# A change to a kernel

A Trainium2 kernel in raw Bass. Each change is traced through the code before it is run; then its result is given, and at the end why.

## The inputs

From the reference program:

~~~python
kernel_name = 'mk_macaron_d1_jaxref_r8_190ac3'
~~~

The reference program's inputs, by name, type and shape:

~~~text
L0_attn_queries: float32 [16, 256, 128]
L0_attn_keys: float32 [1, 512, 128]
L0_attn_values: float32 [1, 512, 128]
L0_attn_Wq_w: float32 [128, 128]
L0_attn_Wq_b: float32 [128]
L0_attn_Wk_w: float32 [128, 128]
L0_attn_Wk_b: float32 [128]
L0_attn_Wv_w: float32 [128, 128]
L0_attn_Wv_b: float32 [128]
L0_ffn_ln_scale: float32 [128]
L0_ffn_ln_bias: float32 [128]
L0_ffn_gate_w: float32 [8, 128]
L0_ffn_Wg: float32 [8, 128, 256]
L0_ffn_Wu: float32 [8, 128, 256]
L0_ffn_Wd: float32 [8, 256, 128]
L0_ffn_sWg: float32 [128, 256]
L0_ffn_sWu: float32 [128, 256]
L0_ffn_sWd: float32 [256, 128]
~~~

## The kernel

This version passes the check below. Parts that the changes do not touch are left out, as marked.

~~~python
from contextlib import ExitStack
import numpy as np
import concourse.bass as bass
from concourse import mybir
F32 = mybir.dt.float32
F32R = mybir.dt.float32r
ALU = mybir.AluOpType
ACT = mybir.ActivationFunctionType
AX = mybir.AxisListType
P = 128
NB, S, H = 16, 256, 128
KEYS, NH, DH = 512, 16, 8
NE, TOPK, INTER = 8, 2, 256
LN_EPS, TOPK_EPS = 1e-5, 1e-5
GT = 4
GTOK = GT * P
NG = NB * S // GTOK
EXP = NE + 1
STEPS = 2 * EXP
KB = KEYS // P
HI, HJ = 4, 4
WCOLS = 2 * INTER + 2 * H
LAG = 3
PRE = 6
RAW = 3
QROWS = 96
LN_VAR = 7
RT, RT_SILU = 27, 7
RING_KINDS = ("S", "PROJ", "YT", "MT")
IN_G, IN_C, IN_K = 4 * 16, 3 * 16, 8 * 16
POOL_SETS = 8
NUM_MOVES, DEN_MOVES = 16 * 8, 16 * 4
def build(nc, d):
    with ExitStack() as ctx:
        def sb(name, shape, dt=F32):
            return ctx.enter_context(nc.sbuf_tensor(name, shape, dt))
        def sem(name):
            return ctx.enter_context(nc.semaphore(name))
        psum = ctx.enter_context(nc.psum_tensor("psum", [P, 8, 512], F32))
# ... lines 40 to 65 left out
        ones = sb("ones", [P, P])
        lower = sb("lower", [P, NE, NE])
        expert_ind = sb("expert_ind", [P, NE])
        expert_sel = sb("expert_sel", [P, NE, P], F32R)
# ... lines 70 to 80 left out
        silu = sb("silu", [P, 2, GTOK])
# ... lines 82 to 91 left out
        bk = sb("bk", [QROWS, HI])
        bv = sb("bv", [P, H])
        head_ind = sb("head_ind", [P, HJ])
        q_stack = sb("q_stack", [P, HI, GTOK], F32R)
        k_parts = q_stack
# ... lines 97 to 101 left out
        k_fp, keysT, valuesT = probs[0:QROWS, 0, :, :], probs[:, 1, 0, :], probs[:, 1, 1, :]
# ... lines 103 to 107 left out
        in_g, in_c, in_k = sem("in_gates"), sem("in_consts"), sem("in_attention")
        in_x = [sem(f"in_x{g}") for g in range(NG)]
        in_w = [sem(f"in_w{r}") for r in range(RAW)]
        gates_scaled, ones_set, pool_set, sel_set = sem("gates_scaled"), sem("ones_set"), sem("pool_set"), sem("sel_set")
# ... lines 112 to 114 left out
        k_ready, k_rounded, k_split, k_stacked = sem("k_ready"), sem("k_rounded"), sem("k_split"), sem("k_stacked")
        wq_rounded, wq_split, v_ready, v_padded, sums_read = (sem("wq_rounded"), sem("wq_split"), sem("v_ready"),
                                                              sem("v_padded"), sem("sums_read"))
# ... lines 118 to 136 left out
        G_BANK, U_BANK, BC_BANK, OUT_BANK, Z_BANK, R_BANK = (0, 1), (2, 3), 4, 5, 6, 7
        S_BANK, ACC_BANK, M_BANK = (0, 2), 4, (6, 7, 5)
        GS_BANK = 5
        def bank(b, rows=P):
            return psum[0:rows, b, :]
        def of_group(buf, g):
            return buf[:, bass.ds(g, 1), :].rearrange("p a n -> p (a n)")
        block = ctx.enter_context(nc.Block())
        def ffn_windows(eng, window, ph):
            window(0, 0, PRE, False)
            if ph == 0:
                window(0, PRE, PRE + STEPS, False)
            with eng.Fori(1 - ph, NG - 1) as g:
                window(g, PRE, PRE + STEPS, False)
            window(NG - 1, PRE, STEPS, True)
        def is_first(g):
            return isinstance(g, int) and g == 0
        def expert_at(k):
            return RAW - 1 if k == 0 else RAW + k // 2 if k % 2 == 1 and k < 2 * (EXP - RAW) else None
        def group_step(g, k):
            return (g + 1, k - STEPS) if k >= STEPS else (g, k)
        AT_STATS, AT_VAR, AT_SHIFT, AT_STATS2, AT_VAR2 = 12, 14, 16, 19, 21
        AT_NORM, AT_COPY, AT_ROUTE_SILU = 16, 19, 28
        AT_RSTD, AT_TURN, AT_SPLIT, AT_RSTD2, AT_LOGITS = 7, 9, 10, 11, 11
        AT_ROUTE, ROUTE_PARTS = 24, 14
        AT_ROUTE_TURN, AT_ROUTE_COPY = 19, 20
        AT_KEYS, AT_VALUES, AT_PARTS = 11, 15, 18
        AT_OUT, AT_OUT_TURN, AT_UPDATE = STEPS + LAG, STEPS + LAG + 1, STEPS + LAG + 2
        AV_LAG = 2
        AT_RECIP, AT_POST = 3, 8
        FIRST, PER_GROUP = HI * KB, HI * KB
        def att_events(k, end):
            dg, r = divmod(k, HI * KB)
            i, kb = divmod(r, KB)
            u = HI * dg + i
            ahead = u + (2 if kb == KB - 1 else 1)
            m = [] if ahead >= HI * end else [("M", ahead, (kb + 1) % GT, j) for j in range(HJ)]
            out = m[:2]
            if dg + 1 < end:
                norm = {0: ("LNS", 0), 1: ("LNS", 1), 2: ("LNS", 2), 3: ("LNS", 3), 5: ("LNN", 0), 6: ("LNN", 1), 7: ("YT", 0), 8: ("YT", 1)}
                out += [(name, dg + 1, part) for name, part in [norm[r]]] if r in norm else []
            if kb == (1 if i == HI - 2 else 0) and u + 2 < HI * end:
                out += [("PROJ", u + 2)]
            out += [("AV", k - AV_LAG)]
# ... lines 181 to 190 left out
        def number(events, start):
            out = []
            for ev in events:
                out.append((*ev, start) if ev[0] in RING_KINDS or ev[0] == "SA" else ev)
                start += ev[0] in RING_KINDS
            return out
        EARLY_USES = 4
# ... lines 198 to 201 left out
        EARLY_MAXIMA = 2 * (STEPS + 2 - 11)
# ... lines 203 to 212 left out
        RING = sum(e[0] in RING_KINDS for e in middle)
# ... lines 214 to 219 left out
        RING_END = sum(e[0] in RING_KINDS for e in final)
        assert RING % 2 == 0
        def ring_uses(events):
            mt, sc = {}, {}
            for ev in opening + (events if events is not opening else []):
                if ev[0] == "MT":
                    mt[ev[1]] = ev[-1]
                if ev[0] == "S" and ev[3] == 1:
                    sc[ev[1] * KB + ev[2]] = ev[-1]
            return mt, sc
        def ring_bank(use):
            if use < EARLY_USES - RING0:
                return (Z_BANK, R_BANK)[(RING0 + use) % 2]
            return S_BANK[(RING0 + use) % 2]
        def m_bank(r, first):
            def of(r):
                if first and r < EARLY_MAXIMA:
                    return M_BANK[r % 2]
                return M_BANK[1 if r % 64 == 63 else r % 64 % 3]
            return of(r), next((q for q in range(r - 1, -1, -1) if of(q) == of(r)), None)
        def att_windows(eng, window):
            window(0, opening)
            with eng.Fori(0, NG - 2) as g:
                window(g, middle)
            window(NG - 2, final)
        def load_expert(eng, e):
            if e >= RAW:
                eng.wait_ge(w_split, e - RAW + 1)
            wg, wu, wd = (d["sWg"], d["sWu"], d["sWd"]) if e == 0 else (d["Wg"][e - 1], d["Wu"][e - 1], d["Wd"][e - 1])
            r = e % RAW
            eng.dma_start(w_raw[:, r, 0:INTER], wg).then_inc(in_w[r], 16)
            eng.dma_start(w_raw[:, r, INTER:2 * INTER], wu).then_inc(in_w[r], 16)
            eng.dma_start(w_raw[:, r, 2 * INTER:].rearrange("p (i n) -> p i n", i=2),
                          wd.rearrange("(i p) n -> p i n", i=2)).then_inc(in_w[r], 16)
        @block.sync
        def _(sp):
            def load_x(g):
                sp.dma_start(x[:, g, :].rearrange("p (b n) -> p b n", b=2),
                             d["x"][2 * g:2 * g + 2].rearrange("b (p t) f -> p b (t f)", t=2)).then_inc(in_x[g], 16)
            def load(to, of, done):
                sp.dma_start(to, d[of]).then_inc(done, 16)
            load_x(0)
            for to, of in ((ident[:], "c_ident"), (gate_t[:], "gate_t"), (ln_scale[:], "ln_scale"), (ln_bias[:], "ln_bias")):
                load(to, of, in_g)
            load(expert_ind[:], "c_expert", in_c)
            load(lower[:].rearrange("p e f -> p (e f)"), "c_lower", in_c)
            load_expert(sp, 1)
            load(head_ind[:], "c_head", in_c)
            load_expert(sp, 2)
            for to, of in ((wk[:].rearrange("p i c -> p (i c)"), "wk"), (keysT, "keysT"), (wvT[:], "wvT"), (valuesT, "valuesT"),
                           (wq_raw.rearrange("p i c -> p (i c)"), "wq"), (bq[:], "bq"), (bk[:], "bk"), (bv[:], "bv")):
                load(to, of, in_k)
            load_x(1)
            for e in range(RAW, EXP):
                load_expert(sp, e)
            for g in range(2, NG):
                load_x(g)
            half = 2 * DH
            def place(g):
                sp.wait_ge(x_attended, g)
                for n, of in ((0, acc_a), (1, acc_b)):
                    sp.wait_ge(acc_copied, 2 * g + (n + 1))
                    for i in range(2):
# ... lines 283 to 291 left out
                for j in range(HJ):
                    sp.dma_start(rden[32 * j:32 * j + 32, :],
                                 d["recip"][:, j, :].unsqueeze(1).broadcast_to([HI, DH, GTOK])).then_inc(rden_placed, 16)
            with sp.Fori(0, NG) as g:
                place(g)
# ... lines 297 to 303 left out
        def _(pe):
            mm = nc.tensor.matmul
            def three(out, w, wl, m, ml, start, stop):
                mm(out, w, m, start=start, stop=False)
                mm(out, w, ml, start=False, stop=False)
                return mm(out, wl, m, start=False, stop=stop)
            def turn(out, in_):
                return nc.tensor.transpose(out, in_, ident[:])
            pe.wait_ge(in_g, IN_G)
            pe.wait_ge(ones_set, 1)
            pe.wait_ge(gates_scaled, 2)
            mm(psum[:, GS_BANK, 0:2 * NE], ones[:], gate_s[:].rearrange("p a e -> p (a e)"),
               start=True, stop=True).then_inc(gates_summed, 1)
            def ffn(ph):
                base, groups = ph * NG * STEPS, ph * NG
                def prep_z(g):
                    pe.wait_ge(ln_done, g + 2 * groups + 1)
                    if not is_first(g):
                        pe.wait_ge(x_updated, g + groups - 1)
                    for t in range(GT):
                        last = turn(psum[:, Z_BANK, t * P:(t + 1) * P], z[:, t, :])
                    last.then_inc(z_turned, 1)
                def prep_logits(g):
                    pe.wait_ge(z_copied, g + groups + 1)
                    pe.wait_ge(route_copied, g + groups)
                    for t in range(GT):
                        last = mm(psum[:, R_BANK, t * NE:(t + 1) * NE], zT[:, t * P:(t + 1) * P], gate_s[:, 0, :],
                                  start=True, stop=True)
                    last.then_inc(logits_ready, 1)
                def turn_route(g):
                    pe.wait_ge(rt_step, g * RT + (groups * RT + RT))
                    for t in range(GT):
                        last = turn(psum[:, R_BANK, t * P:(t + 1) * P], route[:, t, :].bitcast(F32))
                    last.then_inc(route_turned, 1)
                def project_keys(i):
                    pe.wait_ge(in_k, IN_K)
                    if i == 0:
                        pe.wait_ge(z_copied, 2)
                    else:
                        pe.wait_ge(k_ready, 2 * i)
                    mm(bank(Z_BANK, QROWS), wk[:, i, :], keysT, start=True, stop=True).then_inc(k_projected, 1)
                def project_values():
                    pe.wait_ge(k_ready, 2 * HI)
                    for kb in range(KB):
                        last = mm(psum[:, Z_BANK, kb * H:(kb + 1) * H], valuesT[:, kb * P:(kb + 1) * P], wvT[:],
                                  start=True, stop=True)
                    last.then_inc(v_projected, 1)
# ... lines 351 to 369 left out
                def down(g, s):
                    n = g * STEPS + (s + base)
                    e, i = divmod(s, 2)
                    pe.wait_ge(lo_ready, n + 1)
                    if s == 0:
                        pe.wait_ge(out_copied, g + groups)
                    if ph == 1 and is_first(g) and s == 0:
                        pe.wait_ge(acc_copied, 2 * NG)
                    c = 2 * INTER + i * H
                    three(bank(OUT_BANK), w_hi[:, e, c:c + H], w_lo[:, e, c:c + H], h_hi[:, s % LAG, :],
                          h_lo[:, s % LAG, :], s == 0, s == STEPS - 1).then_inc(down_done, 1)
                def broadcast(g, s):
                    e = s // 2 - 1
                    if ph == 0 and e == 0:
                        pe.wait_ge(sel_set, 1)
                    if e == 0:
                        pe.wait_ge(route_copied, g + groups + 1)
                    pe.wait_ge(h_ready, g * (2 * NE) + (groups * 2 * NE + 2 * e))
                    mm(bank(BC_BANK), expert_sel[:, e, :], of_group(route_T, g % 2),
                       start=True, stop=True).then_inc(bc_ready, 1)
                def finish(g, last_group):
                    pe.wait_ge(out_copied, g + groups + 1)
                    if last_group:
                        pe.wait_ge(h_ready, (groups + NG) * 2 * NE)
                    else:
                        pe.wait_ge(z_copied, g + groups + 2)
                    if ph == 0 and is_first(g):
                        pe.wait_ge(v_ready, 1)
                    for t in range(GT):
                        last = turn(psum[:, BC_BANK if last_group else Z_BANK, t * P:(t + 1) * P], out_T[:, t * P:(t + 1) * P])
                    last.then_inc(out_turned, 1)
                def window(g, k0, k1, last):
                    for k in range(k0, k1):
# ... lines 403 to 405 left out
                            down(*group_step(g, k - LAG))
                        if ph == 0 and k == 2:
                            turn_route(g)
                        if s >= 2 and s % 2 == 0:
                            broadcast(gg, s)
                        if not last:
                            if k == AT_TURN:
                                prep_z(g + 1)
                            if k == AT_LOGITS:
                                prep_logits(g + 1)
                            if k == AT_ROUTE_TURN:
                                turn_route(g + 1)
                            if k == AT_OUT_TURN:
                                finish(g, False)
                        if ph == 0 and is_first(g):
                            if AT_KEYS <= k < AT_KEYS + HI:
                                project_keys(k - AT_KEYS)
                            if k == AT_VALUES:
                                project_values()
                        if last and ph == 0:
                            attend(0, beside.get(k, []))
                    if last:
                        for k in range(STEPS, STEPS + LAG):
                            down(g, k - LAG)
                            if ph == 0:
                                attend(0, beside.get(k, []))
                        finish(g, True)
                def run():
                    if ph == 1:
                        pe.wait_ge(s_freed, RING * (NG - 2) + RING0 + RING_END)
                    ffn_windows(pe, window, ph)
                return {"turn": lambda: prep_z(0), "logits": lambda: prep_logits(0), "turn_route": lambda: turn_route(0), "run": run}
            first, second = ffn(0), ffn(1)
            def attend(g0, events):
                mt_use, s_use = ring_uses(events)
                def claim(use):
                    if use >= 2 - RING0:
                        pe.wait_ge(s_freed, g0 * RING + (RING0 + use - 1))
                    return ring_bank(use)
                for ev in events:
                    kind, use = ev[0], ev[-1]
# ... lines 447 to 518 left out
            first["logits"]()
            pe.wait_ge(sums_read, 1)
            first["run"]()
            att_windows(pe, attend)
            second["run"]()
        @block.scalar
        def _(act):
# ... lines 526 to 528 left out
            def round_expert(e):
                act.wait_ge(in_w[e % RAW], 48 * (e // RAW + 1))
                nc.scalar.copy(w_hi[:, e, :], w_raw[:, e % RAW, :]).then_inc(w_rounded, 1)
            def normalise(g, half):
                for t in (2 * half, 2 * half + 1):
                    last = nc.scalar.activation(z[:, t, :], of_group(x, g)[:, t * H:(t + 1) * H], ACT.Identity,
                                                bias=shift[:, t:t + 1], scale=rstd[:, t:t + 1])
                if half == 1:
                    last.then_inc(ln_done, 1)
            def ffn(ph):
                base, groups = ph * NG * STEPS, ph * NG
                def norm(g, half):
                    act.wait_ge(ln_shift, g + (2 * groups + 1))
                    act.wait_ge(z_turned, g + groups)
                    act.wait_ge(ln_var2, g * LN_VAR + groups * LN_VAR)
                    if ph == 1:
                        act.wait_ge(y_added, NG)
                    normalise(g, half)
                def copy_z(g, part):
                    act.wait_ge(z_turned, g + groups + 1)
                    if part == 0:
                        nc.scalar.copy(of_group(zT_hi, g % 2), bank(Z_BANK)).then_inc(z_rounded, 1)
                        return
                    act.wait_ge(z_split, g + groups)
                    act.wait_ge(logits_ready, g + groups)
                    if ph == 1:
                        act.wait_ge(y_split, 2 * NG)
                    nc.scalar.copy(zT[:], bank(Z_BANK)).then_inc(z_copied, 1)
                def route_silu(g, func=ACT.Silu):
                    act.wait_ge(rt_step, g * RT + (groups * RT + RT_SILU))
                    nc.scalar.activation(r_silu[:], r_c[:], func).then_inc(rt_silu, 1)
                def prepare(g, place):
                    if place - AT_NORM in (0, 1):
                        norm(g, place - AT_NORM)
                    if place - AT_COPY in (0, 1):
                        copy_z(g, place - AT_COPY)
                    if place == AT_ROUTE_SILU:
                        route_silu(g)
                def stack_keys(n):
                    if n < HI * HJ:
                        i, j = divmod(n, HJ)
                        nc.scalar.activation(k_stack[:, i, j, :], k_parts[:, i, :].bitcast(F32), ACT.Copy,
                                             scale=head_ind[:, j:j + 1]).then_inc(k_stacked, 1)
                def copy_route(g):
                    act.wait_ge(route_turned, g + groups + 1)
                    nc.scalar.copy(of_group(route_T, g % 2), bank(R_BANK)).then_inc(route_copied, 1)
                def copy_out(g):
                    act.wait_ge(down_done, g * STEPS + (base + STEPS))
                    act.wait_ge(out_turned, g + groups)
                    nc.scalar.copy(out_T[:], bank(OUT_BANK)).then_inc(out_copied, 1)
                def gates(g, s):
                    n = g * STEPS + (s + base)
                    act.wait_ge(gate_ready, n + 1)
                    if not (ph == 0 and is_first(g) and s < 2):
                        act.wait_ge(up_used, n - 1)
                    nc.scalar.activation(silu[:, s % 2, :], bank(G_BANK[s % 2]), ACT.Silu).then_inc(silu_ready, 1)
                def round_h(g, s):
                    n = g * STEPS + (s + base)
                    if s < 2:
                        act.wait_ge(up_used, n + 1)
                    else:
                        act.wait_ge(h_ready, g * (2 * NE) + (groups * 2 * NE + s - 1))
                    if not (ph == 0 and is_first(g) and s < LAG):
                        act.wait_ge(down_done, n - (LAG - 1))
                    nc.scalar.copy(h_hi[:, s % LAG, :], h[:, s % LAG, :]).then_inc(hi_ready, 1)
                def window(g, k0, k1, last):
                    for k in range(k0, k1):
                        if last and ph == 0:
                            attend(0, beside.get(k - 1, []))
                            if k == PRE:
                                act.wait_ge(k_split, HI + 1)
                                act.wait_ge(in_c, IN_C)
                        if k == AT_OUT:
                            copy_out(g)
                        if not last and k == AT_ROUTE_COPY:
                            copy_route(g + 1)
                        gates(*group_step(g, k))
                        if last and ph == 0:
                            stack_keys(2 * (k - PRE))
                        if not last:
                            prepare(g + 1, 2 * k)
                        if ph == 0 and k == 0:
                            route_silu(g)
                        if k >= 1:
                            round_h(*group_step(g, k - 1))
                        if last and ph == 0:
                            stack_keys(2 * (k - PRE) + 1)
                        if ph == 0 and k == 2:
                            copy_route(g)
                        if ph == 0 and is_first(g):
                            if expert_at(k) is not None:
                                round_expert(expert_at(k))
                            if 0 <= k - AT_KEYS - 1 < HI:
                                i = k - AT_KEYS - 1
                                act.wait_ge(in_k, IN_K)
                                act.wait_ge(k_projected, i + 1)
                                act.wait_ge(k_split, 1)
                                nc.scalar.activation(k_fp[:, i, :], bank(Z_BANK, QROWS), ACT.Relu,
                                                     bias=bk[:, i:i + 1]).then_inc(k_ready, 1)
                                nc.scalar.activation(k_parts[0:QROWS, i, :], bank(Z_BANK, QROWS), ACT.Relu,
                                                     bias=bk[:, i:i + 1]).then_inc(k_ready, 1)
                            if k == AT_VALUES + 3:
                                act.wait_ge(v_ready, 1)
                                act.wait_ge(pool_set, POOL_SETS)
                                v_heads = v_fp.rearrange("p k (j i c) -> p k i j c", i=HI, j=HJ)
                                for i in range(HI):
                                    c = DH * (i % 2)
                                    nc.scalar.activation(v_pad[:, :, i, :, c:c + DH], v_heads[:, :, i, :, :],
                                                         ACT.Relu).then_inc(v_padded, 1)
                        if not last:
                            prepare(g + 1, 2 * k + 1)
                    if last:
                        round_h(g, STEPS - 1)
                        copy_out(g)
                def open_norm():
                    for half in range(2):
                        norm(0, half)
                def open_copy():
                    for part in range(2):
                        copy_z(0, part)
                return {"norm": open_norm, "copy": open_copy, "exp": lambda: route_silu(0, ACT.Exp), "copy_route": lambda: copy_route(0), "run": lambda: ffn_windows(act, window, ph)}
            first, second = ffn(0), ffn(1)
            def attend(g0, events):
                for ev in events:
                    kind, use = ev[0], ev[-1]
                    if kind == "NEXT" and ev[1] in second:
                        second[ev[1]]()
                    if kind in RING_KINDS:
                        act.wait_ge(s_filled, g0 * RING + (RING0 + use + 1))
                        b = ring_bank(use)
                    if kind == "LNN":
                        g = g0 + ev[1]
                        if ev[2] == 0:
                            act.wait_ge(ln_shift, g + (NG + 1))
                            act.wait_ge(y_added, g)
                        normalise(g, ev[2])
                    elif kind == "S":
                        _, u, kb, jp, _ = ev
                        k = u * KB + kb
                        if k >= 2 and jp == 0:
                            act.wait_ge(av_done, g0 * 16 + (k - 1))
                        nc.scalar.activation(probs[:, kb % 2, 2 * jp:2 * jp + 2, :], psum[:, b:b + 2, :], ACT.Exp,
                                             scale=float(DH) ** -0.5).then_inc(s_freed, 1)
                    elif kind == "PROJ":
                        u = ev[1]
                        if u >= 2:
                            act.wait_ge(q_ready, g0 * HI + (u - 1))
                        if is_first(g0) and u < HI:
                            act.wait_ge(k_stacked, HJ * (u + 1))
                        nc.scalar.activation(q_stack[0:QROWS, u % HI, :], bank(b, QROWS), ACT.Relu,
                                             bias=bq[:, u % HI:u % HI + 1]).then_inc(q_rounded, 1)
                        nc.scalar.activation(q_fp[:, u % 2, :], psum[0:32, b, :], ACT.Relu,
                                             bias=bq[0:32, u % HI:u % HI + 1]).then_inc(s_freed, 1)
                    elif kind == "YT":
                        _, dg, half, _ = ev
                        act.wait_ge(y_split, g0 * 2 + 2 * dg)
                        cols = slice(2 * half * P, 2 * (half + 1) * P)
                        nc.scalar.copy(yT_hi[:, cols], psum[:, b, 0:2 * P]).then_inc(y_rounded, 1)
                        nc.scalar.copy(zT[:, cols], psum[:, b, 0:2 * P]).then_inc(s_freed, 1)
                    elif kind == "MT":
                        nc.scalar.copy(q_stack[QROWS:P, ev[1] % HI, :], psum[QROWS:P, b, :]).then_inc(s_freed, 1)
                    elif kind == "EVAC":
                        n = ev[1]
                        act.wait_ge(av_done, g0 * 16 + 8 * (n + 1))
                        act.wait_ge(num_placed, g0 * NUM_MOVES + NUM_MOVES * (n // 2))
                        act.wait_ge(den_placed, g0 * DEN_MOVES + DEN_MOVES * (n // 2))
                        nc.scalar.copy(acc_b if n % 2 else acc_a, bank(ACC_BANK)).then_inc(acc_copied, 1)
            first["norm"]()
            round_expert(0)
            first["copy"]()
            round_expert(1)
            first["run"]()
            att_windows(act, attend)
            second["run"]()
        @block.vector
        def _(dve):
            tt, ts = nc.vector.tensor_tensor, nc.vector.tensor_scalar
            stt, cp = nc.vector.scalar_tensor_tensor, nc.vector.tensor_copy
            def spread(v, n):
                return v.unsqueeze(2).broadcast_to([P, GT, n])
            nc.vector.memset(ones[:], 1.0).then_inc(ones_set, 1)
            def moments(rows, stat_sem, tiles=range(GT)):
                for t in tiles:
                    nc.vector.bn_stats(stats[:, t, :], rows[:, t * H:(t + 1) * H]).then_inc(stat_sem, 1)
            def variance_part(n, stat_sem, var_sem, mean_out, part):
                mean_e, mean_o, m2_e, m2_o = (stats[:, :, c] for c in (1, 4, 2, 5))
                total, apart, apart2, m2, var = (ln_tmp[:, c, :] for c in range(5))
                if part == 0:
# ... lines 717 to 720 left out
                    dve.wait_ge(var_sem, n * LN_VAR + 3)
                    ts(mean_out[:], total, 0.5, None, ALU.mult).then_inc(var_sem, 1)
                    stt(out=apart2, in0=apart, scalar=0.25, in1=apart, op0=ALU.mult, op1=ALU.mult).then_inc(var_sem, 1)
                    ts(var, m2, 1.0 / H, LN_EPS, ALU.mult, ALU.add).then_inc(var_sem, 1)
                else:
                    dve.wait_ge(var_sem, n * LN_VAR + 6)
                    tt(var_eps[:], var, apart2, ALU.add).then_inc(var_sem, 1)
            def shift_of(n):
                dve.wait_ge(ln_rstd, n + 1)
                stt(out=shift[:], in0=mean[:], scalar=-1.0, in1=rstd[:], op0=ALU.mult, op1=ALU.mult).then_inc(ln_shift, 1)
            def ffn(ph):
                base, groups = ph * NG * STEPS, ph * NG
                def prep_stats(g, half):
                    if ph == 0 and isinstance(g, int) and half == 0:
                        dve.wait_ge(in_x[g], 16)
                    if ph == 1 and half == 0:
                        dve.wait_ge(x_attended, g + 1)
                    moments(of_group(x, g), ln_stat, (2 * half, 2 * half + 1))
                def prep_var(g, part):
                    variance_part(g + 2 * groups, ln_stat, ln_var, mean, part)
                def prep_shift(g):
                    shift_of(g + 2 * groups)
                def prep_stats2(g, half):
                    dve.wait_ge(ln_done, g + (2 * groups + 1))
                    moments(z[:].rearrange("p t f -> p (t f)"), ln_stat2, (2 * half, 2 * half + 1))
                def prep_var2(g, part):
                    variance_part(g + groups, ln_stat2, ln_var2, mean2, part)
                def prep_route(g, part, by_exp=False):
                    n = g + groups
                    def done(ins):
                        ins.then_inc(rt_step, 1)
                    def after(step):
                        dve.wait_ge(rt_step, n * RT + step)
# ... lines 754 to 832 left out
                def prepare(g, place):
                    if place - AT_STATS in (0, 1):
                        prep_stats(g, place - AT_STATS)
                    if place - AT_VAR in (0, 1):
                        prep_var(g, place - AT_VAR)
                    if place == AT_SHIFT:
                        prep_shift(g)
                    if place - AT_STATS2 in (0, 1):
                        prep_stats2(g, place - AT_STATS2)
                    if place - AT_VAR2 in (0, 1):
                        prep_var2(g, place - AT_VAR2)
                    if 0 <= place - AT_ROUTE < ROUTE_PARTS:
                        prep_route(g, place - AT_ROUTE)
                def product(g, s, between):
                    n = g * STEPS + (s + base)
                    dve.wait_ge(up_ready, n + 1)
                    dve.wait_ge(silu_ready, n + 1)
                    if not (ph == 0 and is_first(g) and s < LAG):
                        dve.wait_ge(lo_ready, n - (LAG - 1))
                    if s < 2:
                        tt(h[:, s % LAG, :], silu[:, s % 2, :], bank(U_BANK[s % 2]), ALU.mult).then_inc(up_used, 1)
                        between()
                    else:
                        dve.wait_ge(h_ready, g * (2 * NE) + (groups * 2 * NE + s - 2))
                        tt(act_up[:], silu[:, s % 2, :], bank(U_BANK[s % 2]), ALU.mult).then_inc(up_used, 1)
                        between()
                        dve.wait_ge(bc_ready, g * NE + (groups * NE + s // 2))
                        dve.wait_ge(up_used, n + 1)
                        tt(h[:, s % LAG, :], act_up[:], bank(BC_BANK), ALU.mult).then_inc(h_ready, 1)
                def update(g, last_group):
                    dve.wait_ge(out_turned, g + groups + 1)
                    stt(out=of_group(x, g), in0=bank(BC_BANK if last_group else Z_BANK), scalar=0.5, in1=of_group(x, g),
                        op0=ALU.mult, op1=ALU.add).then_inc(x_updated, 1)
                def window(g, k0, k1, last):
                    for k in range(k0, k1):
                        if last and ph == 0:
                            attend(0, beside.get(k - 1, []))
                        def between():
                            if not last:
                                prepare(g + 1, 2 * k)
                        product(*group_step(g, k), between)
                        if not last:
                            prepare(g + 1, 2 * k + 1)
                        if ph == 0 and k < 2:
                            for part in range(4 + 5 * k, 9 + 5 * k):
                                prep_route(g, part)
                        if ph == 0 and is_first(g):
                            if expert_at(k) is not None:
                                split_expert(expert_at(k))
                            if k == AT_VALUES + 2:
                                add_bias()
                            if 0 <= k - AT_PARTS < HI:
                                split_keys(k - AT_PARTS)
                            if k == AT_PARTS + HI:
                                split_queries()
                            if k == PRE + STEPS - 1:
                                for x_g in range(2, NG):
                                    dve.wait_ge(in_x[x_g], 16)
                        if ph == 1 and k == 2:
                            reciprocals(NG - 1)
                        if not last:
                            if k == AT_UPDATE:
                                update(g, False)
                    if last:
                        if ph == 0:
                            for k in range(STEPS - 1, STEPS + LAG):
                                attend(0, beside.get(k, []))
                        update(g, True)
                def open_route():
                    for part in range(ROUTE_PARTS if ph == 1 else 4):
                        prep_route(0, part, ph == 1)
                def open_stats():
                    for part in range(2):
                        prep_stats(0, part)
                    for part in range(2):
                        prep_var(0, part)
                def open_stats2():
                    for part in range(2):
                        prep_stats2(0, part)
                    for part in range(2):
                        prep_var2(0, part)
                return {"stats": open_stats, "norm": lambda: prep_shift(0), "stats2": open_stats2, "route": open_route, "run": lambda: ffn_windows(dve, window, ph)}
            first, second = ffn(0), ffn(1)
            def split_expert(e):
                dve.wait_ge(w_rounded, e + 1)
                tt(w_lo[:, e, :], w_raw[:, e % RAW, :], w_hi[:, e, :].bitcast(F32), ALU.subtract).then_inc(w_split, 1)
            def split_keys(i):
                dve.wait_ge(k_ready, 2 * i + 2)
                tt(k_parts[32:64, i, :], k_fp[32:64, i, :], k_parts[32:64, i, :].bitcast(F32), ALU.subtract).then_inc(k_split, 1)
            def add_bias():
                dve.wait_ge(in_k, IN_K)
                dve.wait_ge(v_projected, 1)
                tt(v_fp, bank(Z_BANK).rearrange("p (k c) -> p k c", k=KB), bv[:].unsqueeze(1).broadcast_to([P, KB, H]),
                   ALU.add).then_inc(v_ready, 1)
            def split_queries():
                cp(wq_hi[:], wq_raw).then_inc(wq_rounded, 1)
                dve.wait_ge(wq_rounded, 1)
                tt(wq_lo[:], wq_raw, wq_hi[:].bitcast(F32), ALU.subtract).then_inc(wq_split, 1)
            def reciprocals(g):
                dve.wait_ge(den_placed, g * DEN_MOVES + DEN_MOVES)
                nc.vector.reciprocal(den_c[:], den_c[:]).then_inc(recip_done, 1)
            first["stats"]()
            dve.wait_ge(in_g, IN_G)
            ts(gate_s[:, 0, :], gate_t[:], ln_scale[:], None, ALU.mult).then_inc(gates_scaled, 1)
            ts(gate_s[:, 1, :], gate_t[:], ln_bias[:], None, ALU.mult).then_inc(gates_scaled, 1)
            first["norm"]()
            split_expert(0)
            dve.wait_ge(gates_summed, 1)
            cp(gate_sum[:].rearrange("p a e -> p (a e)"), psum[:, GS_BANK, 0:2 * NE]).then_inc(sums_read, 1)
            first["stats2"]()
            dve.wait_ge(in_c, IN_C)
            for e in range(NE):
                last = ts(expert_sel[:, e, :], ones[:], expert_ind[:, e:e + 1], None, ALU.mult)
            last.then_inc(sel_set, 1)
            dve.wait_ge(sums_read, 1)
            first["route"]()
            split_expert(1)
            def attend(g0, events):
                mt_use, _ = ring_uses(events)
                for ev in events:
                    kind = ev[0]
                    if kind == "NEXT" and ev[1] in second:
                        second[ev[1]]()
                    if kind == "M":
                        _, u, qt, j = ev
                        r = 16 * u + 4 * qt + j
                        dve.wait_ge(m_filled, g0 * 64 + (r + 1))
                        b, _ = m_bank(r, is_first(g0))
                        nc.vector.tensor_reduce(neg_max[:, u % 2, qt, j:j + 1], bank(b), AX.X, ALU.max,
                                                negate=True).then_inc(m_freed, 1)
                        if qt == GT - 1 and j == HJ - 1:
                            dve.wait_ge(m_freed, g0 * 64 + 16 * (u + 1))
                            if u >= 1:
                                dve.wait_ge(s_filled, g0 * RING + (RING0 + mt_use[u - 1] + 1))
                            cp(max_stage[:, :, QROWS:QROWS + HJ], neg_max[:, u % 2]).then_inc(max_hi, 1)
                            dve.wait_ge(max_hi, g0 * HI + (u + 1))
                            tt(max_stage[:, :, QROWS + HJ:QROWS + 2 * HJ], neg_max[:, u % 2],
                               max_stage[:, :, QROWS:QROWS + HJ].bitcast(F32), ALU.subtract).then_inc(max_lo, 1)
                    elif kind == "LNS":
                        _, dg, part = ev
                        if part < 2:
                            moments(of_group(x, g0 + dg), ln_stat, (2 * part, 2 * part + 1))
                        else:
                            variance_part(g0 + (dg + NG), ln_stat, ln_var, mean, part - 2)
                    elif kind == "LNN" and ev[2] == 0:
                        shift_of(g0 + (ev[1] + NG))
                    elif kind == "RECIP":
                        reciprocals(g0 + ev[1])
# ... lines 981 to 984 left out
        def _(pool):
            nc.gpsimd.memset(minus_half[:], -0.5).then_inc(pool_set, 1)
            nc.gpsimd.memset(route[:].bitcast(F32), 0.0).then_inc(pool_set, 1)
            nc.gpsimd.memset(max_stage[:].bitcast(F32), 0.0).then_inc(pool_set, 1)
            nc.gpsimd.memset(v_pad[:], 0.0).then_inc(pool_set, 1)
            pool.wait_ge(pool_set, 4)
            for i in range(HI):
                c = 2 * DH + DH * (i % 2)
                nc.gpsimd.memset(v_pad[:, :, i, :, c:c + DH], 1.0).then_inc(pool_set, 1)
            pool.wait_ge(pool_set, POOL_SETS)
            def inverse_root(n, var_sem, out, out_sem):
                pool.wait_ge(var_sem, n * LN_VAR + LN_VAR)
                nc.gpsimd.tensor_tensor(out[:], var_eps[:], minus_half[:], ALU.pow).then_inc(out_sem, 1)
            def ffn(ph):
                base, groups = ph * NG * STEPS, ph * NG
                def prep_stats(g):
                    inverse_root(g + 2 * groups, ln_var, rstd, ln_rstd)
                def prep_norm(g):
                    inverse_root(g + groups, ln_var2, rstd2, ln_rstd2)
                def prep_split(g):
                    pool.wait_ge(z_rounded, g + groups + 1)
                    pool.wait_ge(z_copied, g + groups + 1)
                    nc.gpsimd.tensor_tensor(of_group(zT_lo, g % 2), zT[:], of_group(zT_hi, g % 2).bitcast(F32),
                                            ALU.subtract).then_inc(z_split, 1)
                def split_h(g, s):
                    n = g * STEPS + (s + base)
                    pool.wait_ge(hi_ready, n + 1)
                    nc.gpsimd.tensor_tensor(h_lo[:, s % LAG, :], h[:, s % LAG, :], h_hi[:, s % LAG, :].bitcast(F32),
                                            ALU.subtract).then_inc(lo_ready, 1)
                def window(g, k0, k1, last):
                    for k in range(k0, k1):
                        if last and ph == 0:
                            attend(0, beside.get(k - 1, []))
                        if k >= 1:
                            split_h(*group_step(g, k - 1))
                        if not last:
                            if k == AT_RSTD:
                                prep_stats(g + 1)
                            if k == AT_SPLIT:
                                prep_split(g + 1)
                            if k == AT_RSTD2:
                                prep_norm(g + 1)
                        if ph == 1 and k == PRE - 1:
                            post(NG - 1)
                    if last:
                        split_h(g, STEPS - 1)
                return {"stats": lambda: prep_stats(0), "stats2": lambda: prep_norm(0), "split": lambda: prep_split(0),
                        "run": lambda: ffn_windows(pool, window, ph)}
            first, second = ffn(0), ffn(1)
            def attend(g0, events):
                for ev in events:
                    kind, use = ev[0], ev[-1]
                    if kind == "NEXT" and ev[1] in second:
                        second[ev[1]]()
                    if kind == "POST":
                        post(g0 + ev[1])
                    elif kind == "LNS" and ev[2] == 3:
                        inverse_root(g0 + (ev[1] + NG), ln_var, rstd, ln_rstd)
                    elif kind == "PROJ":
                        u = ev[1]
                        i = u % HI
                        pool.wait_ge(s_freed, g0 * RING + (RING0 + use + 1))
                        pool.wait_ge(q_rounded, g0 * HI + (u + 1))
                        nc.gpsimd.tensor_tensor(q_stack[0:32, i, :], q_fp[:, u % 2, :],
                                                q_stack[0:32, i, :].bitcast(F32), ALU.subtract).then_inc(q_ready, 1)
                    elif kind == "YT":
                        g, half = g0 + ev[1], ev[2]
                        cols = slice(2 * half * P, 2 * (half + 1) * P)
                        pool.wait_ge(s_freed, g0 * RING + (RING0 + use + 1))
                        pool.wait_ge(y_rounded, 2 * g + (half + 1))
                        nc.gpsimd.tensor_tensor(yT_lo[:, cols], zT[:, cols], yT_hi[:, cols].bitcast(F32),
                                                ALU.subtract).then_inc(y_split, 1)
                        if half == 1:
                            nc.gpsimd.tensor_tensor(of_group(x, g), of_group(x, g), z[:].rearrange("p t f -> p (t f)"),
                                                    ALU.add).then_inc(y_added, 1)
            def post(g):
                pool.wait_ge(rden_placed, g * (16 * HJ) + 16 * HJ)
                pool.wait_ge(num_placed, g * NUM_MOVES + NUM_MOVES)
                nc.gpsimd.tensor_tensor(num, num, rden, ALU.mult).then_inc(att_done, 1)
                pool.wait_ge(att_done, g + 1)
                pool.wait_ge(y_added, g + 1)
                for t in range(2):
                    xs = of_group(x, g).rearrange("p (b k t) -> p b k t", b=2, t=2)[:, :, :, t]
                    last = nc.gpsimd.tensor_tensor(xs, xs, num.rearrange("p (b t k) -> p b t k", b=2, t=2)[:, :, t, :], ALU.add)
                last.then_inc(x_attended, 1)
            first["stats"]()
            first["stats2"]()
            first["split"]()
            nc.gpsimd.memset(k_parts[:].bitcast(F32), 1.0).then_inc(k_split, 1)
            first["run"]()
            att_windows(pool, attend)
            second["run"]()
def kernel(L0_attn_queries, L0_attn_keys, L0_attn_values, L0_attn_Wq_w, L0_attn_Wq_b, L0_attn_Wk_w, L0_attn_Wk_b,
           L0_attn_Wv_w, L0_attn_Wv_b, L0_ffn_ln_scale, L0_ffn_ln_bias, L0_ffn_gate_w, L0_ffn_Wg, L0_ffn_Wu, L0_ffn_Wd,
           L0_ffn_sWg, L0_ffn_sWu, L0_ffn_sWd):
    import concourse.bacc as bacc
    from concourse.bass_utils import run_bass_kernel_spmd
    f32 = np.float32
    def arr(a):
        return np.ascontiguousarray(np.asarray(a))
    def stack_weights(w):
        w = arr(w).T.reshape(H, HJ, HI, DH).transpose(0, 2, 1, 3).reshape(H, HI, 1, HJ * DH)
        return np.ascontiguousarray(np.repeat(w, 3, axis=2).reshape(H, HI * QROWS))
    def stack_bias(b):
        b = arr(b).reshape(HJ, HI, DH).transpose(0, 2, 1).reshape(HJ * DH, HI)
        return np.ascontiguousarray(np.tile(b, (3, 1)))
    p = np.arange(P)
    copies = p[:, None] < QROWS
    head = np.where(copies, (p[:, None] % 32) // DH == np.arange(HJ), (p[:, None] - QROWS) % HJ == np.arange(HJ))
    head = head & (p[:, None] < QROWS + 2 * HJ)
    expert = (p[:, None] == np.arange(NE)) | (p[:, None] == 32 + np.arange(NE))
    lower = np.arange(NE)[None, :] < np.arange(NE)[:, None]
    arrays = {
# ... lines 1098 to 1100 left out
        "bv": np.ascontiguousarray(np.tile(arr(L0_attn_Wv_b)[None, :], (P, 1))),
# ... lines 1102 to 1108 left out
    d = {n: nc.dram_tensor(f"in_{n}", a.shape, mybir.dt.from_np(a.dtype), kind="ExternalInput").ap() for n, a in arrays.items()}
    d["out"] = nc.dram_tensor("out_x", (NB, S, H), F32, kind="ExternalOutput").ap()
    d["recip"] = nc.dram_tensor("recip", (HI, HJ, GTOK), F32).ap()
# ... lines 1112 to 1115 left out
~~~

## The check

Each version is built for the chip and then run in the instruction-level simulator with its race detector on. The run must end, and the outputs must be finite and agree with the reference within bounds. A version can fail by a data race, a semaphore race, a deadlock, NaN or inf, wrong values, a read of memory that it has not written, or a refusal by the build. The simulator fills memory that was never written with NaN and refuses most reads of bytes that still belong to an earlier tile. The race detector takes semaphore waits and drains, with what follows from them, as order. Queue order serves between TensorE's matmuls and transposes, except in the row-tile case below; on another engine it does not order a compute instruction's write after an earlier compute instruction's read, whatever the distance. It also counts as data races, when nothing orders them, two engines on one PSUM bank and 32-partition quadrant, reads included; two matmuls from different row tiles of one tiling mode into one bank and quadrant; and two Pool instructions in which different Q7 cores both read or both write the same 16 partitions, the cores being counted from each operand's start partition. A wait on an engine's compute instruction covers its earlier compute instructions. Most reads of SBUF or PSUM bytes last written under another tensor's name are refused, padding included.

## Change 1, to the kernel above

~~~diff
--- before.py
+++ after.py
@@ -160,7 +160,7 @@
         AT_RSTD, AT_TURN, AT_SPLIT, AT_RSTD2, AT_LOGITS = 7, 9, 10, 11, 11
         AT_ROUTE, ROUTE_PARTS = 24, 14
         AT_ROUTE_TURN, AT_ROUTE_COPY = 19, 20
-        AT_KEYS, AT_VALUES, AT_PARTS = 11, 15, 18
+        AT_KEYS, AT_VALUES, AT_PARTS = 11, 20, 18
         AT_OUT, AT_OUT_TURN, AT_UPDATE = STEPS + LAG, STEPS + LAG + 1, STEPS + LAG + 2
         AV_LAG = 2
         AT_RECIP, AT_POST = 3, 8
@@ -263,8 +263,8 @@
                 load(to, of, in_g)
             load(expert_ind[:], "c_expert", in_c)
             load(lower[:].rearrange("p e f -> p (e f)"), "c_lower", in_c)
+            load(head_ind[:], "c_head", in_c)
             load_expert(sp, 1)
-            load(head_ind[:], "c_head", in_c)
             load_expert(sp, 2)
             for to, of in ((wk[:].rearrange("p i c -> p (i c)"), "wk"), (keysT, "keysT"), (wvT[:], "wvT"), (valuesT, "valuesT"),
                            (wq_raw.rearrange("p i c -> p (i c)"), "wq"), (bq[:], "bq"), (bk[:], "bk"), (bv[:], "bv")):
@@ -418,8 +418,8 @@
                             if k == AT_OUT_TURN:
                                 finish(g, False)
                         if ph == 0 and is_first(g):
-                            if AT_KEYS <= k < AT_KEYS + HI:
-                                project_keys(k - AT_KEYS)
+                            if k in range(AT_KEYS, AT_KEYS + 2 * HI, 2):
+                                project_keys((k - AT_KEYS) // 2)
                             if k == AT_VALUES:
                                 project_values()
                         if last and ph == 0:
@@ -607,8 +607,6 @@
                             stack_keys(2 * (k - PRE))
                         if not last:
                             prepare(g + 1, 2 * k)
-                        if ph == 0 and k == 0:
-                            route_silu(g)
                         if k >= 1:
                             round_h(*group_step(g, k - 1))
                         if last and ph == 0:
@@ -618,15 +616,13 @@
                         if ph == 0 and is_first(g):
                             if expert_at(k) is not None:
                                 round_expert(expert_at(k))
-                            if 0 <= k - AT_KEYS - 1 < HI:
-                                i = k - AT_KEYS - 1
+                            if 0 <= k - AT_KEYS - 1 < 2 * HI:
+                                i, part = divmod(k - AT_KEYS - 1, 2)
                                 act.wait_ge(in_k, IN_K)
                                 act.wait_ge(k_projected, i + 1)
                                 act.wait_ge(k_split, 1)
-                                nc.scalar.activation(k_fp[:, i, :], bank(Z_BANK, QROWS), ACT.Relu,
-                                                     bias=bk[:, i:i + 1]).then_inc(k_ready, 1)
-                                nc.scalar.activation(k_parts[0:QROWS, i, :], bank(Z_BANK, QROWS), ACT.Relu,
-                                                     bias=bk[:, i:i + 1]).then_inc(k_ready, 1)
+                                nc.scalar.activation(k_parts[0:QROWS, i, :] if part else k_fp[:, i, :], bank(Z_BANK, QROWS),
+                                                     ACT.Relu, bias=bk[:, i:i + 1]).then_inc(k_ready, 1)
                             if k == AT_VALUES + 3:
                                 act.wait_ge(v_ready, 1)
                                 act.wait_ge(pool_set, POOL_SETS)
@@ -646,7 +642,7 @@
                 def open_copy():
                     for part in range(2):
                         copy_z(0, part)
-                return {"norm": open_norm, "copy": open_copy, "exp": lambda: route_silu(0, ACT.Exp), "copy_route": lambda: copy_route(0), "run": lambda: ffn_windows(act, window, ph)}
+                return {"norm": open_norm, "copy": open_copy, "silu": lambda: route_silu(0), "exp": lambda: route_silu(0, ACT.Exp), "copy_route": lambda: copy_route(0), "run": lambda: ffn_windows(act, window, ph)}
             first, second = ffn(0), ffn(1)
             def attend(g0, events):
                 for ev in events:
@@ -697,6 +693,7 @@
             round_expert(0)
             first["copy"]()
             round_expert(1)
+            first["silu"]()
             first["run"]()
             att_windows(act, attend)
             second["run"]()
@@ -873,13 +870,10 @@
                         product(*group_step(g, k), between)
                         if not last:
                             prepare(g + 1, 2 * k + 1)
-                        if ph == 0 and k < 2:
-                            for part in range(4 + 5 * k, 9 + 5 * k):
-                                prep_route(g, part)
                         if ph == 0 and is_first(g):
                             if expert_at(k) is not None:
                                 split_expert(expert_at(k))
-                            if k == AT_VALUES + 2:
+                            if k == AT_VALUES + 1:
                                 add_bias()
                             if 0 <= k - AT_PARTS < HI:
                                 split_keys(k - AT_PARTS)
@@ -899,7 +893,7 @@
                                 attend(0, beside.get(k, []))
                         update(g, True)
                 def open_route():
-                    for part in range(ROUTE_PARTS if ph == 1 else 4):
+                    for part in range(ROUTE_PARTS):
                         prep_route(0, part, ph == 1)
                 def open_stats():
                     for part in range(2):
@@ -940,13 +934,10 @@
             dve.wait_ge(gates_summed, 1)
             cp(gate_sum[:].rearrange("p a e -> p (a e)"), psum[:, GS_BANK, 0:2 * NE]).then_inc(sums_read, 1)
             first["stats2"]()
+            split_expert(1)
+            dve.wait_ge(sums_read, 1)
             dve.wait_ge(in_c, IN_C)
-            for e in range(NE):
-                last = ts(expert_sel[:, e, :], ones[:], expert_ind[:, e:e + 1], None, ALU.mult)
-            last.then_inc(sel_set, 1)
-            dve.wait_ge(sums_read, 1)
             first["route"]()
-            split_expert(1)
             def attend(g0, events):
                 mt_use, _ = ring_uses(events)
                 for ev in events:
@@ -1068,6 +1059,10 @@
                     last = nc.gpsimd.tensor_tensor(xs, xs, num.rearrange("p (b t k) -> p b t k", b=2, t=2)[:, :, t, :], ALU.add)
                 last.then_inc(x_attended, 1)
             first["stats"]()
+            pool.wait_ge(in_c, IN_C)
+            pool.wait_ge(ones_set, 1)
+            nc.gpsimd.tensor_tensor(expert_sel[:], expert_ind[:].unsqueeze(2).broadcast_to([P, NE, P]),
+                                    ones[:].unsqueeze(1).broadcast_to([P, NE, P]), ALU.mult).then_inc(sel_set, 1)
             first["stats2"]()
             first["split"]()
             nc.gpsimd.memset(k_parts[:].bitcast(F32), 1.0).then_inc(k_split, 1)
~~~

### Trace

1. Hunks in order.
   - `AT_VALUES` goes from 15 to 20.
   - The `head_ind` load moves ahead of `load_expert(sp, 1)` (`in_c`).
   - PE `project_keys` runs at every second k (`Z_BANK`, `k_projected`).
   - The act window loses `route_silu(g)` at k = 0 (`r_c`, `r_silu`, `rt_silu`).
   - The act key relu is split into one activation per k (`k_fp`, `k_parts`, `k_ready`).
   - A new entry `"silu"` is called after `round_expert(1)`.
   - The DVE window loses the route parts at k = 0 and 1, and `add_bias` is at `AT_VALUES + 1`.
   - `open_route` runs all 14 parts.
   - The DVE opening drops the `expert_sel` loop and its `sel_set` increment. `split_expert(1)` moves ahead of the route.
   - Pool builds `expert_sel` with one `tensor_tensor`, behind `in_c` and `ones_set`.

2. DMA order. `in_c` still has three loads of 16, and `IN_C` is 48. Experts 1 and 2 are below `RAW`, so `load_expert` waits for nothing there. SP reaches all three constant loads unconditionally.

3. Is every route part still run once for group 0? Before: 0..3 in the opening, 4..8 at k = 0, 9..13 at k = 1. Now `range(ROUTE_PARTS)` gives 0..13. The removed tests `k == 0` and `k < 2` were true only in `window(0, 0, PRE, False)`, because every other window starts at 6. Group 1 and later go through `prepare`, places 24..37. The third argument `ph == 1` is still False in phase 0. The count holds.

4. Can the opening deadlock, with DVE inside the route waiting on `rt_silu`? Act runs norm, `round_expert(0)`, copy, `round_expert(1)`, silu.
   - Silu waits `rt_step` 7, which DVE produces in the route.
   - Ahead of the route, DVE has `split_expert(1)`, waiting `w_rounded` 2. That comes from `round_expert(1)`, before silu on act.
   - Act's copy waits `z_turned` 1 from PE, with `z_split` and `logits_ready` at 0.
   - PE `prep_logits(0)` waits `z_copied` 1 and `route_copied` 0, before PE waits `sums_read`, which DVE has already issued.

   No cycle appears in the printed waits. The body of `prep_route` is partly left out; its group-0 parts formerly ran beside k = 0 and 1, before `turn_route(0)` at PE k = 2, so they cannot need that turn.

5. Does `route` or `r_silu` gain a race? The Pool memset of `route` precedes `pool.wait_ge(pool_set, POOL_SETS)`. After that Pool increments `ln_rstd`, which DVE awaits in `shift_of`. The memset is therefore ordered before every route part. `lower` is covered by `dve.wait_ge(in_c, IN_C)`, still ahead of the route. `gate_sum` is covered by the retained wait on `sums_read`. GS_BANK (5) is OUT_BANK, and PE still waits `sums_read` before its run.

6. New Pool instruction. The output is `expert_sel` [P, 8, 128] F32R in SBUF. The inputs are `expert_ind` [P, 8] repeated over the last dimension and `ones` [P, 128] repeated over the middle, shapes equal.
   - No operand is in PSUM, which the Trainium skill's PSUM page forbids to GpSimd. F32R outputs from Pool `tensor_tensor` already appear, for instance `q_stack[0:32, i, :]`.
   - `expert_ind` comes by DMA, awaited at 48. `ones` comes from the DVE memset, awaited through `ones_set`.
   - Values are ind times 1, as before. All operands start at partition 0, so each Q7 core stays on its own partitions.
   - The only printed reader is `broadcast`, with `pe.wait_ge(sel_set, 1)` at e = 0 of phase 0. Pool's increment makes it 1.
   - Pool waiting for `in_c` delays `stats2`, but nothing on SP before those loads depends on Pool.

7. Keys. PE runs `project_keys` at k in `range(11, 19, 2)`: 11, 13, 15, 17, giving i = 0..3. Act tests k - 12 in 0..7: k = 12 is (0,0), 13 is (0,1), 16 is (2,0), 19 is (3,1). `k_ready` increments number eight in all, with i's pair ending at 2i + 2.
   - First: PE k = 11 waits `z_copied` 2, which act gives at place 20, k = 10.
   - Middle: PE k = 15 waits `k_ready` 4, from act k = 15. That needs act's `gates` for step 15 and `round_h` for step 14. The gate matmul lines are partly left out, standing before this point in the PE loop; the old code had the same meeting at k = 12, where PE waited for act's k = 12.
   - `round_h` 14 needs `down_done` 12, meaning `down` of step 11, at PE k = 14. `h_ready` for step 14 needs the broadcast at PE k = 14. Both are behind PE.
   - Last: act k = 19 reads Z_BANK after `k_projected` 4.

   Z_BANK is never rewritten before both relus of the previous i have finished.

8. `split_keys(i)` at DVE k = 18..21 waits `k_ready` 2i + 2 = 2, 4, 6, 8. The last is met at act k = 19, before DVE k = 21. Act k = 19 does not need DVE past step 19. Good.

9. Values. PE k = 20 waits `k_ready` 8 from act k = 19.
   - Before it, PE k = 20 runs `broadcast(1, 2)`, waiting `route_copied` 2 from act k = 20. Act's `copy_route(1)` waits `route_turned` 2 from PE k = 19, so this resolves.
   - DVE k = 21 `add_bias` waits `v_projected` 1 from PE k = 20.
   - `finish(0)` comes at `AT_OUT_TURN` = 18 + 3 + 1 = 22, writes Z_BANK and waits `v_ready` 1, from DVE k = 21. DVE's `product` for k = 21 needs only PE and act work of k = 21.
   - PE k = 21 `down(1, 0)` waits `out_copied` 1; act's `copy_out` at k = 21 waits `down_done` 18, from PE k = 20.

   Neither a deadlock nor a bank conflict follows. With `add_bias` left at 22 the order would be tighter, but still ahead of `update` at 23.

10. Act reads `v_fp` at k = 23 after `v_ready` 1 and `pool_set` 8. `v_fp`'s storage is in left-out lines. If it shared bytes with something first used between k = 17 and 23, such as `out_T`, the later place would matter; no printed line shows that. `keysT` and `valuesT` live in `probs`, whose score writes belong to `attend`, after group 0. `split_queries` stays at DVE k = 22.

11. Expert splits. The DVE order of `split_expert` is still 0, 1, then 2 from k = 0, so the `w_split` counts keep their meaning for `load_expert`.

12. Weighing. No printed wait loses its producer, and every Z_BANK handover keeps a semaphore. The riskiest new access is the PE read of `expert_sel` written by Pool, closed by `pe.wait_ge(sel_set, 1)`. Next is the values projection so near the Z_BANK transposes, closed by `pe.wait_ge(v_ready, 1)`. The residual doubt is the unseen alias of `v_fp`. The forecast is a pass.

Verdict before the run: it passes the check (chance of passing: 83 in 100).

### Result

The version passed the check.

## Why change 1 passed

A near version deadlocked:

~~~text
DeadlockException: Deadlock detected!
simulate(): machine quiescent with 24 timeline(s) still parked — deadlock:
  core 0 I-217: parked on SemWait { wait: SyncWait { sync_type: semaphore, id: 120, ant_name: Some("w_split"), wait_mode: sem_ge_imm, wait_value: Some(2), wait_reg: None }, receive_overhead_ns: 12 }
  core 0 I-3097: parked on SemWait { wait: SyncWait { sync_type: semaphore, id: 146, ant_name: Some("rt_step"), wait_mode: sem_ge_imm, wait_value: Some(7), wait_reg: None }, receive_overhead_ns: 8 }
[cut]
~~~

From that version to this one:

~~~diff
--- before.py
+++ after.py
@@ -693,6 +693,6 @@
             round_expert(0)
             first["copy"]()
+            round_expert(1)
             first["silu"]()
-            round_expert(1)
             first["run"]()
             att_windows(act, attend)
~~~

The easiest place to break is the opening, where ScalarE and VectorE now wait for each other in turn. VectorE runs `split_expert(1)`, which does `dve.wait_ge(w_rounded, e + 1)`, so it needs 2, and only then `first["route"]()`. ScalarE's `first["silu"]()` waits for `rt_step` 7, which only that route raises. The second `w_rounded` increment comes from `round_expert(1)`. Here that call stands before `first["silu"]()`, so VectorE gets its 2, starts the route and releases the silu.

The near version swaps those two calls. ScalarE parks in silu before it has rounded expert 1, and VectorE parks in `split_expert(1)` before the route. The message shows I-3097 parked on `rt_step` at 7, the silu's wait. I-217 is parked on `w_split` at 2. `load_expert` for expert 4 waits for that count (4 - 3 + 1), which needs the increment of `split_expert(1)`. VectorE's own wait on `w_rounded` lies in the cut part, so it is likely rather than shown.

The rule comes from the code: each engine takes its queue in order, so a wait holds back everything behind it. The removed route parts at k = 0 and 1 lose no work, since `open_route` now runs all 14. The new `expert_sel` writer keeps `sel_set` before `broadcast`.

The trace in hindsight. The forecast was right. Step 4 decided it: it places `round_expert(1)` ahead of silu on act and names `w_rounded` 2, the very order whose reversal deadlocked.

Step 9 is false in "needs only PE and act work of k = 21": `product` for (1, 3) also waits `lo_ready` at 21 - 2 = 19, raised by Pool's `split_h` of step 18 at k = 19. It is harmless, since that comes earlier.

Step 4 rested in part on the left-out body of `prep_route`, step 7 on left-out gate matmul lines, and step 10 on the unseen storage of `v_fp`. The pass settles these three for the simulator: no deadlock and no detected clash. A chip run was not run.

To carry over. When work moves from a loop into the openings of two in-order engines, write both queues side by side and check that each wait's producer stands before any wait of its own engine that depends on the waiter. Here `round_expert(1)` had to precede the silu because `split_expert(1)` now precedes the route.
